# A change to a kernel

A Trainium2 kernel in raw Bass. Each change is traced through the code before it is run; then its result is given, and at the end why.

## The inputs

From the reference program:

~~~python
kernel_name = 'mk_gnn_preln_d4_gnn_r8_f8f24a'
~~~

The reference program's inputs, by name, type and shape:

~~~text
x: float32 [6250, 64]
src: int32 [206250]
dst: int32 [206250]
edge_attr_5: float32 [206250, 5]
edge_attr_64: float32 [206250, 64]
edge_weight: float32 [206250]
L0_gnn_W1: float32 [64, 64]
L0_gnn_b1: float32 [64]
L0_gnn_W2: float32 [64, 64]
L0_gnn_b2: float32 [64]
L0_gnn_W3: float32 [64, 64]
L0_gnn_b3: float32 [64]
L1_gnn_W1: float32 [64, 64]
L1_gnn_b1: float32 [64]
L1_gnn_W2: float32 [64, 64]
L1_gnn_b2: float32 [64]
L2_gnn_Wh: float32 [64, 64]
L2_gnn_bh: float32 [64]
L2_gnn_Wm: float32 [64, 64]
L2_gnn_bm: float32 [64]
L2_gnn_We: float32 [192, 64]
L2_gnn_be: float32 [64]
L2_gnn_Wl: float32 [64, 64]
L2_gnn_r1_W1: float32 [64, 64]
L2_gnn_r1_b1: float32 [64]
L2_gnn_r1_W2: float32 [64, 64]
L2_gnn_r1_b2: float32 [64]
L2_gnn_r2_W1: float32 [64, 64]
L2_gnn_r2_b1: float32 [64]
L2_gnn_r2_W2: float32 [64, 64]
L2_gnn_r2_b2: float32 [64]
L2_gnn_r3_W1: float32 [64, 64]
L2_gnn_r3_b1: float32 [64]
L2_gnn_r3_W2: float32 [64, 64]
L2_gnn_r3_b2: float32 [64]
L3_gnn_W_lin: float32 [64, 128]
L3_gnn_b_lin: float32 [128]
L3_gnn_W_edge: float32 [5, 128]
L3_gnn_b_edge: float32 [128]
L3_gnn_att: float32 [1, 2, 128]
L3_gnn_bias: float32 [64]
~~~

## The kernel

This version passes the check below. Parts that the changes do not touch are left out, as marked.

~~~python
from contextlib import ExitStack
import concourse.bass as bass
from concourse import mybir
F32 = mybir.dt.float32
BF16 = mybir.dt.bfloat16
F16 = mybir.dt.float16
I32 = mybir.dt.int32
ALU = mybir.AluOpType
ACT = mybir.ActivationFunctionType
AX = mybir.AxisListType
P = 128
D = 64
N = 6250
E = 206250
NH = -(-N // P)
NP = NH * P
# ... lines 17 to 31 left out
RD = 2
# ... lines 33 to 37 left out
CH = 4
CHUNKS = [(c, min(CH, NH - c)) for c in range(0, NH, CH)]
NCH = len(CHUNKS)
LA = HEADS * D + HEADS * NB5 + HEADS
# ... lines 42 to 47 left out
TAIL = LA - HEADS * D
MS, ND = 256, 512
NBS, NBD = -(-NP // MS), -(-NP // ND)
NCELL = NBS * NBD
K1 = NCELL + 1
UT = 2
NU = -(-((E + NCELL * UT * P) // (UT * P)) // 4) * 4
NUB = -(-(NU + 1) // P)
NT = NU * UT
ASLOTS = NT * P
BLK = MS // P * ND
PAD_S = 300.0
DIG = 3
assert BC % (2 * U) == 0 and BC + DIG <= P
BIGPOS = float(1 << 26)
PART = 5
FULL = NBD - 1
# ... lines 65 to 73 stand in the diff
        self.eng, self.sem, self.n, self.base = eng, sem, 0, None
    def __call__(self, ins):
        ins.then_inc(self.sem, 1)
        self.n += 1
        self.eng.wait_ge(self.sem, self.n if self.base is None else self.base + self.n)
def build(nc, a, out):
    ctx = ExitStack()
    with ctx:
        def sb(name, shape, dt=F32):
            return ctx.enter_context(nc.sbuf_tensor(name, shape, dt))
        def sem(name):
            return ctx.enter_context(nc.semaphore(name))
        rec_a = nc.dram_tensor("rec_a", (ASLOTS, RD), F32).ap()
        unit_cell = nc.dram_tensor("unit_cell", (P, NUB), F32).ap()
        adj = nc.dram_tensor("adj", (NCELL + 4, P, BLK), F32).ap()
# ... lines 89 to 92 left out
        ident = sb("ident", [P, P])
# ... lines 94 to 122 left out
        tail_ring = [arena[:, r * PART * BLK:r * PART * BLK + 13 * P].rearrange("p (c x) -> p c x", c=13) for r in range(4)]
        a_ring4 = [arena[:, r * PART * BLK:(r + 1) * PART * BLK].rearrange("p (c x) -> p c x", c=PART) for r in range(4)]
# ... lines 125 to 156 left out
        dinv = sb("dinv", [P, NH])
# ... lines 158 to 160 left out
        hs = sb("hs", [P, NH, D])
        acc = sb("acc", [P, NH, D])
# ... lines 163 to 165 left out
        gat = sb("gat", [P, 2, U, HEADS * D])
# ... lines 167 to 172 left out
        attr_t = sb("attr_t", [D, U * P])
        pay = sb("pay", [P, 2, U, RW])
        a5 = sb("a5", [P, 2, U, NB5])
        gat_flat = gat[:].rearrange("p q u d -> p (q u d)")
        oh_flat = onehot[:].rearrange("p q u l -> p (q u l)")
        oh16 = onehot[:].rearrange("p q u l -> p (q u l)").bitcast(BF16)
        bh_hi = oh16[:, 0:2 * U * NH].rearrange("p (q u h) -> p q u h", q=2, u=U)
        bh_lo = oh16[:, 2 * U * P:4 * U * P].rearrange("p (q u l) -> p q u l", q=2, u=U)
        zero_bf = sb("zero_bf", [P, ND // P * D], BF16)
        tile_iota = oh_flat[:, 0:TT]
# ... lines 183 to 188 stand in the diff
        h16 = h[:].rearrange("p h d -> p (h d)").bitcast(BF16)
        counts = h16[:, 0:NB * K1].rearrange("p (b k) -> p b k", b=NB)
        gat16 = gat_flat.bitcast(BF16)
        block_cnt = hs[:].rearrange("p h d -> p (h d)")[0:NB, 1024 + 5 * K1:1024 + 6 * K1]
        digits = gat16[0:NB, 0:DIG * K1].rearrange("p (g k) -> p g k", g=DIG)
        base_i = gat_flat[0:NB, 2 * K1:3 * K1].bitcast(I32)
        part_i = gat_flat[0:NB, 3 * K1:4 * K1].bitcast(I32)
        acc16 = acc[:].rearrange("p h d -> p (h d)").bitcast(F16)
        cell_oh = acc16[:, 0:2 * U * K1].rearrange("p (q j k) -> p q j k", q=2, j=U)
        s_oh = acc16[:, 0:2 * UT * MS].rearrange("p (q t s) -> p q t s", q=2, t=UT)
        d_oh = acc16[:, 2 * UT * MS:2 * UT * (MS + ND)].rearrange("p (q t s) -> p q t s", q=2, t=UT)
        stage = [gat_flat[:, 0:BLK], gat_flat[:, BLK:2 * BLK], oh_flat[:, 0:BLK], oh_flat[:, BLK:2 * BLK]]
        masked = hs[:].rearrange("p h d -> p (h d)")[:, 0:HEADS * U * P].rearrange("p (h u l) -> p h u l", h=HEADS, u=U)
        penalty = acc[:].rearrange("p h d -> p (h d)")[:, 0:U * P].rearrange("p (u l) -> p u l", u=U)
        wrow = acc[:].rearrange("p h d -> p (h d)")[:, U * P:U * P + U * LA].rearrange("p (u w) -> p u w", u=U)
# ... lines 204 to 211 stand in the diff
        for r in "123":
            for s in "12":
                mlp_name[f"r{r}_{s}"] = (f"r{r}_W{s}", f"r{r}_b{s}")
        w_mlp = {m: sb(f"w_{m}", [D, D]) for m in MLPS}
        b_mlp = {m: sb(f"b_{m}", [D, 1]) for m in MLPS}
# ... lines 217 to 222 left out
        att_bc = hs_flat[:, 0:o5].rearrange("p (h t d) -> p h t d", h=HEADS, t=2)
        we5_bc = hs_flat[:, o5:o6].rearrange("p (k h d) -> p k h d", k=NB5, h=HEADS)
        be5_bc = hs_flat[:, o6:o6 + HEADS * D].rearrange("p (h d) -> p h d", h=HEADS)
# ... lines 226 to 269 left out
        v_posa = sem("v_posa")
        d_taba = sem("d_taba")
        v_uoh = sem("v_uoh")
        p_unit = sem("p_unit")
        v_unit = sem("v_unit")
# ... lines 275 to 282 stand in the diff
        p_hist = sem("p_hist")
        p_hist_end = sem("p_hist_end")
        v_hist = sem("v_hist")
        p_deg = sem("p_deg")
        dve_ln = sem("dve_ln")
        act_ln = sem("act_ln")
        v_h = sem("v_h")
        n_tr = sem("n_tr")
        n_cp = sem("n_cp")
        n_mm = sem("n_mm")
        n_ev = sem("n_ev")
# ... lines 294 to 304 left out
        e_cp = [sem(f"e_cp{k}") for k in range(4)]
        e_mm = [sem(f"e_mm{k}") for k in range(4)]
        e_z = [sem(f"e_z{k}") for k in range(4)]
        e_fn = [sem(f"e_fn{k}") for k in range(4)]
        e_msg = [sem(f"e_msg{k}") for k in range(4)]
# ... lines 310 to 316 stand in the diff
        def run_ahead(eng, ahead, now, after=None):
            def group(i, q, more=True):
                now(i, q)
                if more:
# ... lines 321 to 324 left out
            with eng.Fori(0, TI - 1) as i:
# ... lines 326 to 329 left out
        def buckets(eng, t, i, q):
            word = eng.value_load(hi_row[t][0:1, bass.ds(i * 2 + q, 1)], min_val=0, max_val=(1 << 24) - 1)
# ... lines 332 to 338 left out
        def _(sp):
            for key, name in ((1, "src"), (0, "dst")):
# ... lines 341 to 347 left out
            sp.dma_start(rec_src.rearrange("(p g u) r -> p g (u r)", p=P, u=U),
                         pay[:, 0].rearrange("p u r -> p (u r)").unsqueeze(1).to_broadcast([P, TT // U, U * RW]))\
# ... lines 350 to 356 left out
            sp.dma_start(cell_bc, unit_cell.rearrange("(o p) b -> o (p b)", o=1).to_broadcast([P, P * NUB]))\
# ... lines 358 to 362 left out
            for r in range(4):
                sp.sem_inc(d_cell[r], 16)
            with sp.Fori(0, NU // 4) as i:
                for r in range(4):
                    hold(sp, v_unit, i * 4 + (r + 3))
                    cell = sp.value_load(target[:, bass.ds(i * 4 + r, 1)], min_val=0, max_val=NCELL + 3)
                    sp.dma_start(adj[bass.ds(cell, 1)].rearrange("o p x -> p (o x)"), stage[r]).then_inc(d_cell[r], 16)
            for r in range(4):
                sp.wait_ge(d_cell[r], 16 + NU // 4 * 16)
            for q in range(2):
                sp.wait_ge(d_scat[1][q], EI * 16 * U)
            sp.dma_start(tabs[1][:, 0:TT, :], rec_src.rearrange("(p t) r -> p t r", p=P)[:, :, 0:RD]).then_inc(d_tab, 16)
            by_dst = adj[0:NCELL].rearrange("(s d) p x -> p d s x", d=NBD)
            for k in range(5):
# ... lines 377 to 385 stand in the diff
                    sp.dma_start(tail_ring[n][:, 0:m], by_dst[:, FULL, s0:s0 + m, half * ND:half * ND + P]).then_inc(d_adj[n], 16)
            def store_table(stage_, table, tile):
                sp.wait_ge(n_ev, NCH * (stage_ + 1))
                sp.dma_start(nodes_rows(table), tile).then_inc(d_table, 16)
            rec = rec_src.rearrange("(p t) r -> p t r", p=P)
            def load_pay(k, i, q):
                sp.dma_start(pay[:, q], rec[:, bass.ds(i * (2 * U) + q * U, U), :]).then_inc(d_pay[k][q], 16)
            def load_all_pay(k):
# ... lines 394 to 397 left out
                with sp.Fori(1, TI) as i:
# ... lines 399 to 401 left out
            for k in range(2):
                store_table(EV_PQ + k, q_table[k], acc[:])
                load_all_pay(k)
            sp.wait_ge(n_ev, NCH * (EV_ATT + 1))
            sp.dma_start(nodes_rows(h_table), proj[:, :, 0:HEADS * D]).then_inc(d_table, 16)
# ... lines 407 to 413 stand in the diff
        @block.gpsimd
        def _(pool):
            nc.gpsimd.memset(ident[:], 0.0).then_inc(s_const, 1)
            nc.gpsimd.memset(ones[:], 1.0).then_inc(s_const, 1)
# ... lines 418 to 422 left out
            nc.gpsimd.iota(iota16[:], [[1, ND]], base=0, channel_multiplier=0,
# ... lines 424 to 427 left out
            nc.gpsimd.affine_select(out=ident[:], in_=ident[:], compare_op=ALU.not_equal, fill=1.0,
# ... lines 429 to 435 left out
            for key, table in ((0, rec_a), (1, rec_src)):
                with pool.Fori(0, EI) as i:
                    for q in range(2):
                        hold(pool, a_ring[key], i * 2 + (q + 1))
                        for u in range(U):
                            src = gat64[q][:, u, 0:RD] if key == 0 else pay[:, q, u, :]
                            nc.gpsimd.indirect_dma_start(
                                table, bass.IndirectOffsetOnAxis(ring_i[:, q, u:u + 1], 0), src, None,
# ... lines 444 to 446 left out
            def gather_pass(k, table, tables_stored, rows):
                pool.wait_ge(d_table, tables_stored)
                with pool.Fori(0, TI) as i:
                    for q in range(2):
                        hold(pool, e_idx[k], i * 2 + (q + 1))
                        for u in range(U):
                            nc.gpsimd.indirect_dma_start(
                                rows[q][:, u, :], None, table,
                                bass.IndirectOffsetOnAxis(ring_i[:, q, u:u + 1], 0)).then_inc(d_gat[k][q], 16)
# ... lines 456 to 460 left out
        def _(act):
            def load(dst, src):
                act.dma_start(dst, src).then_inc(s_w, 16)
                loads[0] += 1
# ... lines 465 to 472 stand in the diff
                load(b_mlp[m][:], a["L2_gnn_" + bn].rearrange("(d o) -> d o", o=1))
            load(w_pq[:, 0:D], a["L2_gnn_We"][0:D, :])
            load(w_pq[:, D:2 * D], a["L2_gnn_We"][D:2 * D, :])
            load(w_ew[:, 0:D], a["L2_gnn_We"][2 * D:3 * D, :])
            load(w_ew[:, D:2 * D], a["L2_gnn_Wl"])
            load(be_bc[:], row(a["L2_gnn_be"]).to_broadcast([P, D]))
            load(w_ha[:, 0:HEADS * D], a["L3_gnn_W_lin"])
            load(b_ha[:, 0:HEADS * D], row(a["L3_gnn_b_lin"]).to_broadcast([P, HEADS * D]))
            load(hs_flat[:, 0:o5],
                 a["L3_gnn_att"].rearrange("o h d -> o (h d)").to_broadcast([P, HEADS * 2 * D]))
            load(hs_flat[:, o5:o6],
                 a["L3_gnn_W_edge"].rearrange("(o k) d -> o (k d)", o=1).to_broadcast([P, NB5 * HEADS * D]))
            load(hs_flat[:, o6:o6 + HEADS * D], row(a["L3_gnn_b_edge"]).to_broadcast([P, HEADS * D]))
            for hd in range(HEADS):
                load(w_tail[hd * NB5:(hd + 1) * NB5, :], a["L3_gnn_W_edge"][:, hd * D:(hd + 1) * D])
            load(w_tail[2 * NB5:2 * NB5 + 2, :], a["L3_gnn_b_edge"].rearrange("(h d) -> h d", h=HEADS))
            load(bias_bc[:], row(a["L3_gnn_bias"]).to_broadcast([P, D]))
            assert loads[0] == W_LOADS, loads[0]
            def fill_pair(i, q):
                cols = bass.ds(i * (2 * U) + q * U, U)
                act.copy(ring_i[:, q, :], pos_a[:, cols])
                act.copy(gat64[q][:, :, 0], s_in[:, cols])
                act.copy(gat64[q][:, :, 1], d_in[:, cols]).then_inc(a_ring[0], 1)
            def fill_pairs():
# ... lines 497 to 499 left out
                with act.Fori(1, EI) as i:
# ... lines 501 to 506 left out
            def load_attr(i, q):
                g = i * (2 * U) + q * U
                act.dma_start(pay[:, q, :, 8:RW], at64[:, bass.ds(g, U), :]).then_inc(d_attr[q], 16)
                act.dma_start(a5[:, q], at5[:, bass.ds(g, U), :]).then_inc(d_attr[q], 16)
            def fill_record(i, q):
                cols = bass.ds(i * (2 * U) + q * U, U)
# ... lines 513 to 515 left out
                act.copy(pay[:, q, :, 2:2 + NB5], a5[:, q]).then_inc(a_ring[1], 1)
            def fill_records():
# ... lines 518 to 525 left out
                with act.Fori(1, EI) as i:
# ... lines 527 to 531 left out
            def root(n):
                act.wait_ge(dve_ln, n + 1)
                act.activation(stat[:], stat2[:], ACT.Sqrt).then_inc(act_ln, 1)
            def node_copies(tr, ev, dst, rows):
                for c, (_, n) in enumerate(CHUNKS):
                    act.wait_ge(n_tr, NCH * tr + c + 1)
                    if c >= 2:
                        act.wait_ge(n_mm, NCH * ev + c - 1)
                    act.copy(dst[0:rows, c % 2, 0:n * P], bank[c % 2][0:rows, 0:n * P]).then_inc(n_cp, 1)
            with act.Fori(0, NB) as b:
                hold(act, p_cnt, b * (BC // U) + (BC // U + 2))
                act.copy(counts[0:BC, bass.ds(b, 1), :], bank[0][0:BC, 0:K1].unsqueeze(1)).then_inc(a_cnt, 1)
            fill_pairs()
# ... lines 545 to 555 stand in the diff
                act.wait_ge(n_tr, NCH * TR_L2 + c + 1)
                act.copy(FT[0][:, c0_ * P:(c0_ + n) * P], bank[c % 2][0:D, 0:n * P]).then_inc(n_cp, 1)
            def layer_act(j, m, dst):
                for c, (c0_, n) in enumerate(CHUNKS):
                    act.wait_ge(f_mm, NCH * j + c + 1)
                    act.activation(dst[:, c0_ * P:(c0_ + n) * P], bank[2 + c % 2][0:D, 0:n * P], ACT.Silu,
                                   bias=b_mlp[m][:, 0:1]).then_inc(f_act, 1)
            def propagate_act(k):
                def copies(i, q):
                    hold(act, e_tr[k], i * 2 + (q + 1))
                    for b in range(2):
                        act.copy(onehot_t[:, b * 512:(b + 1) * 512], bank[b][:])
                        last = act.copy(attr_t[:, b * 512:(b + 1) * 512], bank[2 + b][0:D, :])
# ... lines 569 to 585 left out
            with act.Fori(0, TI) as i:
                for q in range(2):
                    hold(act, e_tr[2], i * 2 + (q + 1))
                    act.copy(onehot_t[:, 0:512], bank[0][:])
                    act.copy(onehot_t[:, 512:1024], bank[1][:]).then_inc(e_cp[2], 1)
            def copies(i, q):
                hold(act, e_tr[3], i * 2 + (q + 1))
                act.copy(onehot_t[:, 0:512], bank[0][:])
                act.copy(onehot_t[:, 512:1024], bank[1][:]).then_inc(e_cp[3], 1)
# ... lines 595 to 600 left out
        def _(pe):
            mm = nc.tensor.matmul
            pe.wait_ge(s_const, 8)
            pe.sem_inc(a_cnt, 1)
# ... lines 605 to 619 left out
            mm(bank[2][0:1, 0:K1], ones[0:NB, 0:1], block_cnt, start=True, stop=True).then_inc(p_total, 1)
            pe.wait_ge(v_start, 1)
            mm(bank[3][0:NB, 0:K1], tri[0:NB, 0:NB], block_cnt, start=True, stop=False)
            mm(bank[3][0:NB, 0:K1], ones[0:1, 0:NB], start_pos[:], start=False, stop=True).then_inc(p_bases, 1)
            pe.wait_ge(d_digits, 16 * DIG)
            with pe.Fori(0, NB) as b:
                for c in range(BC):
# ... lines 627 to 630 left out
                    mm(bank[j][:, 0:K1], earlier[0:BC + DIG, c:c + 1].to_broadcast([BC + DIG, P]),
                       counts[0:BC + DIG, bass.ds(b, 1), :].rearrange("p o k -> p (o k)"), start=False, stop=True).then_inc(p_rk, 1)
            pe.wait_ge(v_sel, CE + U)
            for key in (1,):
                pe.wait_ge(v_l[2 * key], NH)
                mm(bank[0][:, 0:NH], tri[:], cnt[:], start=True, stop=True)
                mm(bank[1][:, 0:NH], ones[:], cnt[:], start=True, stop=True).then_inc(p_base, 1)
# ... lines 638 to 642 left out
            for key in range(2):
# ... lines 644 to 652 left out
                mm(bank[6][0:NH, 0:P], zero_bf[:, 0:NH], zero_bf[:, 0:P], start=False, stop=True)\
                    .then_inc(p_hist_end, 1)
                pe.wait_ge(v_hist, key + 1)
                nc.tensor.transpose(bank[7][:, 0:NH], hist_sb[:], ident[0:NH, 0:NH]).then_inc(p_deg, 1)
            mm(bank[0][:, 0:K1], ones[0:1, :], start_u[:], start=True, stop=True).then_inc(p_units, 1)
            pe.wait_ge(s_w, 16 * W_LOADS)
            def transposes(tr, wait_h, src=h, width=D):
                def chunk(c):
                    c0_, n = CHUNKS[c]
                    if c == 0:
                        pe.wait_ge(v_h, wait_h)
                    if c >= 2:
                        pe.wait_ge(n_cp, NCH * tr + c - 1)
                    for j in range(n):
                        last = nc.tensor.transpose(bank[c % 2][0:width, j * P:(j + 1) * P], src[:, c0_ + j, :], ident[:])
                    last.then_inc(n_tr, 1)
                return chunk
            def project(ev, lhs, weights, width, tr=None, chunk=None):
                if chunk:
                    chunk(0)
                for c, (_, n) in enumerate(CHUNKS):
                    if chunk:
                        if c + 1 < NCH:
                            chunk(c + 1)
                        pe.wait_ge(n_cp, NCH * tr + c + 1)
                    if c >= 2:
                        pe.wait_ge(n_ev, NCH * ev + c - 1)
                    for j in range(n):
# ... lines 681 to 714 stand in the diff
                        pe.wait_ge(v_uoh, i * 2 + (q + 1))
                        pe.wait_ge(v_unit, i * 2 + (q + 1))
                        for half in range(2):
                            for t in range(UT):
                                last = mm(bank[2 * q + half][:, 0:ND], s_oh[:, q, t, half * P:(half + 1) * P], d_oh[:, q, t, :],
                                          start=t == 0, stop=t == UT - 1)
                        last.then_inc(p_unit, 1)
# ... lines 722 to 734 stand in the diff
                pe.wait_ge(ready, value)
                for c, (c0_, n) in enumerate(CHUNKS):
                    if c >= 2:
                        pe.wait_ge(f_act, NCH * j + c - 1)
                    mm(bank[2 + c % 2][0:D, 0:n * P], w_mlp[m][:], src[:, c0_ * P:(c0_ + n) * P],
                       start=True, stop=True).then_inc(f_mm, 1)
            def propagate(k):
                e = 5 + k
                def transposed(i, q):
                    pe.wait_ge(e_oh[e], i * 2 + (q + 1))
                    pe.wait_ge(d_pay[k][q], i * 16 + 16)
                    for u in range(U):
                        nc.tensor.transpose(bank[u // 4][:, u % 4 * P:(u % 4 + 1) * P], onehot[:, q, u, :], ident[:])
                        last = nc.tensor.transpose(bank[2 + u // 4][0:D, u % 4 * P:(u % 4 + 1) * P],
                                                   pay[:, q, u, 8:RW], ident[:])
                    last.then_inc(e_tr[k], 1)
                def products(i, q):
                    his = buckets(pe, 1, i, q)
                    pe.wait_ge(e_cp[k], i * 2 + (q + 1))
                    for u in range(U):
                        at = attr_t[:, u * P:(u + 1) * P]
                        mm(bank[5][:, u * D:(u + 1) * D], at, w_ew[:, D:2 * D], start=True, stop=True)
                        mm(bank[4][:, u * D:(u + 1) * D], at, w_ew[:, 0:D], start=True, stop=False)
                        last = mm(bank[4][:, u * D:(u + 1) * D], onehot_t[:, u * P:(u + 1) * P],
                                  hs_flat[:, bass.ds(his[u // 2] * D, D)], start=False, stop=True)
                    last.then_inc(e_mm[k], 1)
                def sums(i, q):
                    pe.wait_ge(e_msg[k], i * 2 + (q + 1))
                    for u in range(U):
                        last = mm(bank[6 + q][:, u // 2 * D:(u // 2 + 1) * D], onehot[:, q, u, :], msg[:, u, :],
                                  start=u % 2 == 0, stop=u % 2 == 1)
                    last.then_inc(e_out[e], 1)
                run_ahead(pe, transposed, products, sums)
            def ft(c, j):
                return FT[1][:, (c * CH + j) * P:(c * CH + j + 1) * P]
            layer_pe(0, "h", FT[0], n_cp, NCH * (TR_L2 + 1))
# ... lines 771 to 777 stand in the diff
            layer_pe(2, "r1_2", FT[2], f_act, NCH * 2)
            layer_pe(3, "m", FT[1], f_res, NCH)
            layer_pe(4, "r2_1", FT[1], f_res, NCH * 2)
            layer_pe(5, "r2_2", FT[2], f_act, NCH * 5)
            layer_pe(6, "r3_1", FT[1], f_res, NCH * 3)
            layer_pe(7, "r3_2", FT[2], f_act, NCH * 7)
            pe.wait_ge(f_res, NCH * 4)
            project(EV_PQ + 1, ft, w_pq[:], 2 * D)
            for c, (c0_, n) in enumerate(CHUNKS):
                if c >= 2:
                    pe.wait_ge(n_cp, NCH * TR_BACK + c - 1)
                for j in range(n):
                    last = nc.tensor.transpose(bank[c % 2][:, j * D:(j + 1) * D], ft(c, j), ident[0:D, 0:D])
                last.then_inc(n_tr, 1)
# ... lines 792 to 798 stand in the diff
                last.then_inc(e_tr[k], 1)
            def look_up(k, i, q, table):
                his = buckets(pe, 1, i, q)
                pe.wait_ge(e_cp[k], i * 2 + (q + 1))
                for u in range(U):
                    last = mm(bank[7][:, u * HEADS:(u + 1) * HEADS], onehot_t[:, u * P:(u + 1) * P],
                              table[:, bass.ds(his[u // 2] * HEADS, HEADS)], start=True, stop=True)
# ... lines 806 to 809 left out
            def masked_transposes(i, q):
                pe.wait_ge(e_msg[2], i * 2 + (q + 1))
                for u in range(U):
                    for hd in range(HEADS):
                        o = (2 * hd + u % 2) * P
                        last = nc.tensor.transpose(bank[2 + u // 2][:, o:o + P], masked[:, hd, u, :], ident[:])
# ... lines 816 to 820 left out
            def weighted_sums(i, q):
                pe.wait_ge(e_msg[3], i * 2 + (q + 1))
                for u in range(U):
                    o = u // 2 % 2 * LAS
                    last = mm(bank[2 + u // 4][:, o:o + LA], onehot[:, q, u, :], wrow[:, u, :],
                              start=u % 2 == 0, stop=u % 2 == 1)
                last.then_inc(e_out[8], 1)
# ... lines 828 to 834 stand in the diff
            do = Chain(dve, v_ch)
            def wide(ap, width):
                return ap.unsqueeze(2).to_broadcast([P, ap.shape[1], width])
            do(v.memset(tab_a[:, :, 1], 0.0))
# ... lines 839 to 841 left out
            do(v.memset(zero_bf[:], 0.0))
            do(v.memset(zeros_nh[:], 0.0))
            dve.wait_ge(s_const, 8)
            do(v.tensor_tensor(not_first[:], ones[:, 0:1], ident[:, 0:1], ALU.subtract))
# ... lines 846 to 857 left out
            do(v.scalar_tensor_tensor(cell_f, s_blk, float(NBD), d_blk, ALU.mult, ALU.add))
# ... lines 859 to 868 left out
            def rank_cells():
                dve.sem_inc(p_cnt, 2)
# ... lines 871 to 889 left out
                v.tensor_scalar(start_pos[:, 0:NCELL], start_u[:, 0:NCELL], float(UT * P), None, ALU.mult).then_inc(v_start, 1)
# ... lines 891 to 898 left out
                v.tensor_scalar(digits[:, 2, :], base_i, 65536.0, None, ALU.mult).then_inc(v_digits, 1)
# ... lines 900 to 907 left out
                def places(b, g):
# ... lines 909 to 912 left out
                    v.scalar_tensor_tensor(pos_a[:, bass.ds(b * BC + (g - 1) * U, 2 * U)], pos16_p[:], float(NT), pos16_i[:],
                                           ALU.mult, ALU.add).then_inc(v_posa, 1)
                dve.sem_inc(v_sel, U)
# ... lines 916 to 925 left out
            def rank(key):
# ... lines 927 to 957 left out
                with dve.Fori(0, NH) as b:
# ... lines 959 to 961 left out
                    dve.sem_inc(s_passed, 1)
# ... lines 963 to 970 left out
            def histogram(key):
                base = 2 * EI * key
                def group(i, q):
                    cols = bass.ds(i * (2 * U) + q * U, U)
                    v.tensor_tensor(bh_hi[:, q], iota_hi[:].unsqueeze(1).to_broadcast([P, U, NH]),
                                    wide(hi_f[key][:, cols], NH), ALU.is_equal)
                    v.tensor_tensor(bh_lo[:, q], iota_lo[:].unsqueeze(1).to_broadcast([P, U, P]),
                                    wide(lo_f[key][:, cols], P), ALU.is_equal).then_inc(v_oh, 1)
# ... lines 979 to 990 left out
            def map_units():
# ... lines 992 to 1006 left out
                v.tensor_copy(target[:, 0:NU], cell_bc[0:1, 0:NU]).then_inc(v_target, 1)
# ... lines 1008 to 1015 left out
            def norm_relu(n):
# ... lines 1017 to 1021 left out
                v.tensor_scalar(stat2[:], stat2[:], 1.0 / D, LN_EPS, ALU.mult, ALU.add).then_inc(dve_ln, 1)
# ... lines 1023 to 1025 left out
                v.tensor_scalar(h[:], h[:], 0.0, None, ALU.max).then_inc(v_h, 1)
            def feed_indices(k, t, i, q):
                g = i * (2 * U) + q * U
                v.tensor_copy(ring_i[:, q, :], tabs[t][:, bass.ds(g, U), 0]).then_inc(e_idx[k], 1)
            def feed_onehot(k, t, i, q):
                g = i * (2 * U) + q * U
                v.tensor_tensor(onehot[:, q], iota_lo[:].unsqueeze(1).to_broadcast([P, U, P]),
                                wide(tabs[t][:, bass.ds(g, U), 1], P), ALU.is_equal).then_inc(e_oh[k], 1)
            def edge_pass(k, t, sums, width, product=None):
# ... lines 1035 to 1038 left out
                with dve.Fori(0, TI) as i:
                    adds.base, adds.n = i * (2 * PAIRS), 0
                    for q in range(2):
# ... lines 1042 to 1045 left out
                        dve.sem_inc(s_passed, 1)
# ... lines 1047 to 1052 left out
            dve.wait_ge(s_w, 16 * W_LOADS)
# ... lines 1054 to 1065 left out
            for f in range(NB5):
                do(v.tensor_tensor(both, we5_bc[:, f], att_bc[:, :, 1, :], ALU.mult))
# ... lines 1068 to 1070 left out
            def unit_hot(i, r):
                q = r % 2
                for t in range(UT):
                    v.tensor_scalar(s_oh[:, q, t, :], iota16[:, 0:MS], tab_a[:, bass.ds(i * (4 * UT) + (r * UT + t), 1), 0],
                                    None, ALU.is_equal)
                    last = v.tensor_scalar(d_oh[:, q, t, :], iota16[:], tab_a[:, bass.ds(i * (4 * UT) + (r * UT + t), 1), 1],
                                           None, ALU.is_equal)
                last.then_inc(v_uoh, 1)
            def build_adjacency():
                do(v.memset(stage[3], 0.0))
                dve.sem_inc(v_unit, 2)
                dve.wait_ge(d_taba, 16)
                unit_hot(0, 0)
                with dve.Fori(0, NU // 4) as i:
                    for r in range(4):
# ... lines 1086 to 1089 left out
                        dve.wait_ge(d_cell[r], i * 16 + 16)
                        dve.wait_ge(v_unit, i * 4 + (r + 2))
                        for half in range(2):
                            cols = slice(half * ND, (half + 1) * ND)
                            last = v.scalar_tensor_tensor(stage[r][:, cols], stage[(r + 3) % 4][:, cols],
# ... lines 1095 to 1101 stand in the diff
                    v.tensor_tensor(hs[:, c0_:c0_ + n, :],
# ... lines 1103 to 1129 stand in the diff
                for c, (c0_, n) in enumerate(CHUNKS):
                    dve.wait_ge(n_mm, NCH * (EV_PQ + k) + c + 1)
                    pq = bank[2 + c % 2][:, 0:n * 2 * D].rearrange("p (h d) -> p h d", d=2 * D)
                    do(v.tensor_tensor(hs[:, c0_:c0_ + n, :], pq[:, :, 0:D],
                                       be_bc[:].unsqueeze(1).to_broadcast([P, n, D]), ALU.add))
                    v.tensor_copy(acc[:, c0_:c0_ + n, :], pq[:, :, D:2 * D]).then_inc(n_ev, 1)
                if k == 1:
                    for c, (c0_, n) in enumerate(CHUNKS):
                        dve.wait_ge(n_tr, NCH * TR_BACK + c + 1)
                        xs = x[:, c0_:c0_ + n, :]
                        v.tensor_tensor(xs, xs, bank[c % 2][:, 0:n * D].rearrange("p (h d) -> p h d", d=D), ALU.add)\
                            .then_inc(n_cp, 1)
                dve.wait_ge(d_table, 16 * (1 + k))
                do(v.memset(acc[:], 0.0))
                dve.wait_ge(d_tab, 16)
                def product(i, q):
# ... lines 1146 to 1151 left out
                    v.tensor_tensor(msg, msg, bank[5][:].rearrange("p (u d) -> p u d", d=D), ALU.mult)\
                        .then_inc(e_msg[k], 1)
                edge_pass(5 + k, 1, (acc_flat, psum_rows), D, product)
            def residual(j, n, other):
                for c, (c0_, m) in enumerate(CHUNKS):
                    dve.wait_ge(f_act, NCH * j + c + 1)
                    cols = slice(c0_ * P, (c0_ + m) * P)
                    v.tensor_tensor(FT[1][:, cols], FT[1][:, cols], other[:, cols], ALU.add).then_inc(f_res, 1)
            propagate(0)
            v.tensor_tensor(h[:], acc[:], wide(mean_w[:], D), ALU.mult).then_inc(v_h, 1)
            for c, (c0_, n) in enumerate(CHUNKS):
                dve.wait_ge(n_tr, NCH * TR_MEAN + c + 1)
                cols = slice(c0_ * P, (c0_ + n) * P)
                v.tensor_tensor(FT[1][:, cols], FT[1][:, cols], bank[c % 2][0:D, 0:n * P], ALU.add).then_inc(n_cp, 1)
# ... lines 1166 to 1171 left out
            dve.wait_ge(n_cp, NCH * (TR_BACK + 1))
            do(v.tensor_tensor(x[:], x[:], acc[:], ALU.add))
            norm_relu(3)
            for c, (c0_, n) in enumerate(CHUNKS):
                dve.wait_ge(n_mm, NCH * EV_ATT + c + 1)
# ... lines 1177 to 1183 left out
                last.then_inc(n_ev, 1)
            dve.wait_ge(n_ev, NCH * (EV_ATT + 1))
# ... lines 1186 to 1192 left out
            with dve.Fori(0, TI) as i:
                adds.base, adds.n = i * (2 * PAIRS), 0
                steps.base, steps.n = i * (2 * SC), 0
                for q in range(2):
# ... lines 1197 to 1210 left out
                    v.tensor_tensor(masked[:, 1], penalty, wide(sc6[:, :, 1], P), ALU.add).then_inc(e_msg[2], 1)
                    dve.wait_ge(e_msg[2], g + 1)
                    dve.sem_inc(s_passed, 1)
# ... lines 1214 to 1249 left out
            sums = acc_a.rearrange("p (h w) -> p h w", w=LA)
# ... lines 1251 to 1260 left out
            v.tensor_tensor(t, t, rden[:], ALU.mult).then_inc(v_h, 1)
            for c, (c0_, n) in enumerate(CHUNKS):
                dve.wait_ge(n_mm, NCH * EV_TAIL + c + 1)
                xs = x[:, c0_:c0_ + n, :]
                v.tensor_tensor(xs, xs, bank[2 + c % 2][:, 0:n * D].rearrange("p (h d) -> p h d", d=D), ALU.add)\
                    .then_inc(n_ev, 1)
            dve.wait_ge(n_ev, NCH * (EV_TAIL + 1))
            v.tensor_tensor(x[:], x[:], bias_bc[:].unsqueeze(1).to_broadcast([P, NH, D]), ALU.add).then_inc(v_h, 1)
# ... lines 1269 to 1287 left out
~~~

## The check

Each version is built for the chip and then run in the instruction-level simulator with its race detector on. The run must end, and the outputs must be finite and agree with the reference within bounds. A version can fail by a data race, a semaphore race, a deadlock, NaN or inf, wrong values, a read of memory that it has not written, or a refusal by the build. The simulator fills memory that was never written with NaN and refuses most reads of bytes that still belong to an earlier tile. The race detector takes semaphore waits and drains, with what follows from them, as order. Queue order serves between TensorE's matmuls and transposes, except in the row-tile case below; on another engine it does not order a compute instruction's write after an earlier compute instruction's read, whatever the distance. It also counts as data races, when nothing orders them, two engines on one PSUM bank and 32-partition quadrant, reads included; two matmuls from different row tiles of one tiling mode into one bank and quadrant; and two Pool instructions in which different Q7 cores both read or both write the same 16 partitions, the cores being counted from each operand's start partition. A wait on an engine's compute instruction covers its earlier compute instructions. Most reads of SBUF or PSUM bytes last written under another tensor's name are refused, padding included.

## Change 1, to the kernel above

~~~diff
--- before.py
+++ after.py
@@ -65,9 +65,10 @@
 TAILS = [(0, 0, 13), (0, 13, 12), (1, 0, 13), (1, 13, 11)]
 PARTS = FULL * PART + len(TAILS)
 LASTSUB = (NP - FULL * ND) // P
+DUOS = FULL // 2
 assert LASTSUB == 1 and NH == 2 * NBS - 1
 assert NBS == PART * 5 and FULL % 4 == 0 and PARTS % 4 == 0
-TR_L2, TR_MEAN, TR_BACK, TR_ATT, TR_TAIL = 5, 6, 7, 8, 9
+TR_L2, TR_MEAN, TR_BACK, TR_ATT, TR_TAIL = 4, 5, 6, 7, 8
 EV_PQ, EV_ATT, EV_TAIL = 5, 7, 8
 class Chain:
     def __init__(self, eng, sem):
@@ -183,6 +184,11 @@
         junk = [onehot_t[:, n * ND:n * ND + K1] for n in range(2)]
         hT = attr_t[:].rearrange("d (q n) -> d q n", q=2)
         tail_t = onehot_t[0:TAIL, :].rearrange("d (q n) -> d q n", q=2)
+        halves = lambda t, n: t[n * D:(n + 1) * D]
+        out_t = acc[:].rearrange("p h d -> p (h d)")[:, 0:DUOS * ND]
+        out_tail = attr_t[:, 0:P]
+        dinv_t = [(gat_flat if n < 4 else oh_flat)[:, n % 4 * ND:(n % 4 + 1) * ND] for n in range(DUOS)]
+        dinv_tail = oh_flat[0:D, 2 * ND:2 * ND + P]
         zed, msg = [gat[:, q].rearrange("p u d -> p (u d)")[:, U * D:2 * U * D].rearrange("p (u d) -> p u d", u=U)
                     for q in range(2)]
         row_of = lambda n, dt=F32: hs[:].rearrange("p h d -> p (h d)")[0:1, 1024 + n * K1:1024 + (n + 1) * K1].bitcast(dt)
@@ -204,8 +210,8 @@
         hs_flat = hs[:].rearrange("p h d -> p (h d)")
         acc_flat = acc[:].rearrange("p h d -> p (h d)")
         bank = [ctx.enter_context(nc.psum_tensor(f"bank{n}", [P, 512], F32)) for n in range(8)]
-        w_conv = [sb(f"w_conv{k}", [D, D]) for k in range(5)]
-        b_conv = [sb(f"b_conv{k}", [P, D]) for k in range(5)]
+        w_conv = [sb(f"w_conv{k}", [2 * D, D]) for k in range(5)]
+        b_conv = [sb(f"b_conv{k}", [2 * D, 1]) for k in range(5)]
         CONVS = ["L0_gnn_W1", "L0_gnn_W2", "L0_gnn_W3", "L1_gnn_W1", "L1_gnn_W2"]
         MLPS = ["h", "r1_1", "r1_2", "m", "r2_1", "r2_2", "r3_1", "r3_2"]
         mlp_name = {"h": ("Wh", "bh"), "m": ("Wm", "bm")}
@@ -275,8 +281,10 @@
         d_cell = [sem(f"d_cell{r}") for r in range(4)]
         d_adj = [sem(f"d_adj{r}") for r in range(4)]
         e_part = sem("e_part")
-        e_chunk = sem("e_chunk")
-        v_chunk = sem("v_chunk")
+        p_dinv = sem("p_dinv")
+        a_dinv = sem("a_dinv")
+        e_scaled = sem("e_scaled")
+        a_out = sem("a_out")
         d_attr = [sem(f"d_attr{q}") for q in range(2)]
         d_tab = sem("d_tab")
         v_oh = sem("v_oh")
@@ -310,7 +318,7 @@
         d_pay = [[sem(f"d_pay{k}{q}") for q in range(2)] for k in range(4)]
         e_v = [sem(f"e_v{k}") for k in range(2)]
         d_out = sem("d_out")
-        W_LOADS = 2 * len(CONVS) + 2 * len(MLPS) + 14
+        W_LOADS = 4 * len(CONVS) + 2 * len(MLPS) + 14
         def hold(eng, s, value):
             eng.wait_ge(s, value)
             eng.sem_inc(s_passed, 1)
@@ -377,9 +385,9 @@
                 with sp.Fori(0, FULL // 4) as i:
                     for n in range(4 * PART):
                         sp.wait_ge(e_part, i * (4 * PART) + (k * PARTS + n + 1))
-                        s0 = n % PART * PART
+                        s0 = n % (2 * PART) // 2 * PART
                         sp.dma_start(a_ring4[n % 4],
-                                     by_dst[:, bass.ds(i * 4 + n // PART, 1), s0:s0 + PART, :].rearrange("p o s x -> p (o s) x"))\
+                                     by_dst[:, bass.ds(i * 4 + (n // (2 * PART) * 2 + n % 2), 1), s0:s0 + PART, :].rearrange("p o s x -> p (o s) x"))\
                             .then_inc(d_adj[n % 4], 16)
                 for n, (half, s0, m) in enumerate(TAILS):
                     sp.wait_ge(e_part, k * PARTS + FULL * PART + n + 1)
@@ -407,7 +415,7 @@
             sp.dma_start(nodes_rows(aj_table), proj[:, :, HEADS * D + HEADS:PW]).then_inc(d_table, 16)
             load_all_pay(2)
             load_all_pay(3)
-            sp.wait_ge(v_h, 10)
+            sp.wait_ge(v_h, 7)
             sp.dma_start(out[0:(NH - 1) * P, :].rearrange("(h l) d -> l h d", l=P), x[:, 0:NH - 1, :]).then_inc(d_out, 16)
             sp.dma_start(out[(NH - 1) * P:N, :], x[0:LAST, NH - 1, :]).then_inc(d_out, 16)
             sp.wait_ge(d_out, 32)
@@ -465,8 +473,9 @@
             loads = [0]
             row = lambda v: v.rearrange("(o d) -> o d", o=1)
             for k, name in enumerate(CONVS):
-                load(w_conv[k][:], a[name])
-                load(b_conv[k][:], row(a[name.replace("W", "b")]).to_broadcast([P, D]))
+                for n in range(2):
+                    load(halves(w_conv[k], n), a[name])
+                    load(halves(b_conv[k], n), a[name.replace("W", "b")].rearrange("(d o) -> d o", o=1))
             for m in MLPS:
                 wn, bn = mlp_name[m]
                 load(w_mlp[m][:], a["L2_gnn_" + wn])
@@ -545,11 +554,27 @@
             root(0)
             root(1)
             node_copies(0, 0, hT, D)
+            for n in range(DUOS):
+                act.wait_ge(p_dinv, n + 1)
+                act.copy(dinv_t[n], bank[n % 2][:]).then_inc(a_dinv, 1)
+            act.wait_ge(p_dinv, DUOS + 1)
+            act.copy(dinv_tail, bank[2][0:D, 0:P]).then_inc(a_dinv, 1)
+            def outputs(k):
+                fn = ACT.Identity if k in (2, 4) else ACT.Relu
+                for n in range(DUOS):
+                    act.wait_ge(e_scaled, k * (DUOS + 1) + n + 1)
+                    cols = out_t[:, n * ND:(n + 1) * ND]
+                    act.activation(cols, cols, fn, bias=b_conv[k][:, 0:1]).then_inc(a_out, 1)
+                act.wait_ge(e_scaled, (k + 1) * (DUOS + 1))
+                act.activation(out_tail, out_tail, fn, bias=b_conv[k][0:D, 0:1]).then_inc(a_out, 1)
             fill_records()
-            for k in range(1, 5):
-                if k == 3:
-                    root(2)
-                node_copies(k, k, hT, D)
+            outputs(0)
+            outputs(1)
+            outputs(2)
+            root(2)
+            node_copies(2, 3, hT, D)
+            outputs(3)
+            outputs(4)
             root(3)
             act.wait_ge(s_w, 16 * W_LOADS)
             for c, (c0_, n) in enumerate(CHUNKS):
@@ -681,34 +706,76 @@
                         b, o = bank[2 + c % 2], j * width
                         if o + width > 512:
                             b, o = bank[4 + c % 2], 0
-                        last = mm(b[:, o:o + width], lhs(c, j), weights, start=True, stop=True)
+                        last = mm(b[:, o:o + width], lhs(c, j), weights(c) if callable(weights) else weights, start=True, stop=True)
                     last.then_inc(n_mm, 1)
+            def spread_dinv():
+                for c, (c0_, n) in enumerate(CHUNKS):
+                    duo, half = c // 2, c % 2
+                    if c >= 4 and half == 0:
+                        pe.wait_ge(a_dinv, duo - 1 if duo < DUOS else DUOS)
+                    b = bank[duo % 2] if duo < DUOS else bank[2]
+                    for j in range(n):
+                        last = mm(halves(b, half)[:, j * P:(j + 1) * P], dinv[:, c0_ + j:c0_ + j + 1].to_broadcast([P, D]), ident[:],
+                                  start=True, stop=True)
+                    if half or duo == DUOS:
+                        last.then_inc(p_dinv, 1)
             def conv(k):
-                def tile(slot, cell, half, b):
-                    return a_ring4[slot][:, cell, half * ND + b * P:half * ND + (b + 1) * P]
-                with pe.Fori(0, FULL // 4) as i:
-                    for c in range(4):
-                        pe.wait_ge(v_chunk, i * 4 + (k * NBD + c + 1))
-                        sums = bank[6 + c % 2][:, 0:ND // P * D]
-                        mm(sums, zero_bf[:, 0:P], zero_bf[:], start=True, stop=False)
-                        for n in range(c * PART, (c + 1) * PART):
-                            pe.wait_ge(d_adj[n % 4], i * (PART * 16) + (k * (PARTS // 4) + n // 4 + 1) * 16)
-                            for cell in range(PART):
-                                for half in range(2):
-                                    m = (n % PART * PART + cell) * 2 + half
-                                    for b in range(ND // P if m < NH else 0):
-                                        last = mm(sums[:, b * D:(b + 1) * D], tile(n % 4, cell, half, b), hs[:, m, :],
-                                                  start=False, stop=False)
-                            if n < (c + 1) * PART - 1:
-                                last.then_inc(e_part, 1)
-                        mm(sums, zero_bf[:, 0:P], zero_bf[:], start=False, stop=True).then_inc(e_part, 1)
-                pe.wait_ge(v_chunk, k * NBD + FULL + 1)
+                for duo in range(DUOS):
+                    sums = [halves(bank[6 + duo % 2], n) for n in range(2)]
+                    seq = k * (DUOS + 1) + duo
+                    if seq >= 2:
+                        pe.wait_ge(e_scaled, seq - 1 if duo >= 2 else k * (DUOS + 1))
+                    for part in range(PART):
+                        g = duo * 2 * PART + part * 2
+                        for n in range(2):
+                            pe.wait_ge(d_adj[(g + n) % 4], 16 * (k * (PARTS // 4) + (g + n) // 4 + 1))
+                        for cell in range(PART):
+                            for half in range(2):
+                                m = (part * PART + cell) * 2 + half
+                                if m < NH:
+                                    last = [mm(sums[n], hs[:, m, :], a_ring4[(g + n) % 4][:, cell, half * ND:(half + 1) * ND],
+                                               start=m == 0, stop=False) for n in range(2)]
+                        if part < PART - 1:
+                            for n in range(2):
+                                last[n].then_inc(e_part, 1)
+                    for j in range(ND // P):
+                        for n in range(2):
+                            last[n] = mm(sums[n][:, j * P:(j + 1) * P], hs[:, (duo * 2 + n) * (ND // P) + j, :], ident[:],
+                                         start=False, stop=j == ND // P - 1)
+                    for n in range(2):
+                        last[n].then_inc(e_part, 1)
+                pe.wait_ge(e_scaled, k * (DUOS + 1) + DUOS - 1)
+                sums = bank[6][0:D, 0:P]
                 for n, (half, s0, cells) in enumerate(TAILS):
                     pe.wait_ge(d_adj[n], (k + 1) * (PARTS // 4) * 16)
                     for cell in range(cells):
-                        last = mm(bank[6][:, 0:D], tail_ring[n][:, cell, :], hs[:, (s0 + cell) * 2 + half, :],
-                                  start=n == 0 and cell == 0, stop=n == len(TAILS) - 1 and cell == cells - 1)
-                    last.then_inc(e_part, 1)
+                        last = mm(sums, hs[:, (s0 + cell) * 2 + half, :], tail_ring[n][:, cell, :], start=n == 0 and cell == 0, stop=False)
+                    if n < len(TAILS) - 1:
+                        last.then_inc(e_part, 1)
+                mm(sums, hs[:, NH - 1, :], ident[:], start=False, stop=True).then_inc(e_part, 1)
+            def out_chunk(c, j):
+                if c == 2 * DUOS:
+                    return out_tail
+                return halves(out_t, c % 2)[:, c // 2 * ND + j * P:c // 2 * ND + (j + 1) * P]
+            def project_out(k):
+                for c, (_, n) in enumerate(CHUNKS):
+                    if c % 2 == 0:
+                        pe.wait_ge(a_out, (k - 1) * (DUOS + 1) + c // 2 + 1)
+                    if c >= 2:
+                        pe.wait_ge(n_ev, NCH * k + c - 1)
+                    for j in range(n):
+                        last = mm(bank[2 + c % 2][:, j * D:(j + 1) * D], out_chunk(c, j), halves(w_conv[k], c % 2), start=True, stop=True)
+                    last.then_inc(n_mm, 1)
+            def back(k, tr):
+                for c, (_, n) in enumerate(CHUNKS):
+                    if c % 2 == 0:
+                        pe.wait_ge(a_out, k * (DUOS + 1) + c // 2 + 1)
+                    if c >= 2:
+                        pe.wait_ge(n_cp, NCH * tr + c - 1)
+                    for j in range(n):
+                        o = c % 2 * D
+                        last = nc.tensor.transpose(bank[c % 2][:, j * D:(j + 1) * D], out_chunk(c, j), ident[o:o + D, o:o + D])
+                    last.then_inc(n_tr, 1)
             def build_adjacency():
                 with pe.Fori(0, NU // 2) as i:
                     for q in range(2):
@@ -722,13 +789,21 @@
             pe.sem_inc(p_unit, 1)
             pe.sem_inc(e_part, 4)
             for k in range(5):
-                project(k, lambda c, j: hT[:, c % 2, j * P:(j + 1) * P], w_conv[k][:], D,
-                        tr=k, chunk=transposes(k, k + 1))
+                if k in (0, 3):
+                    tr = 0 if k == 0 else 2
+                    project(k, lambda c, j: hT[:, c % 2, j * P:(j + 1) * P], w_conv[k][0:D, :], D,
+                            tr=tr, chunk=transposes(tr, 1 if k == 0 else 2))
+                else:
+                    project_out(k)
                 pe.wait_ge(n_ev, NCH * (k + 1))
                 if k == 0:
+                    spread_dinv()
+                    pe.wait_ge(a_dinv, DUOS + 1)
                     build_adjacency()
                 conv(k)
-            chunk = transposes(TR_L2, 6)
+                if k in (2, 4):
+                    back(k, 1 if k == 2 else 3)
+            chunk = transposes(TR_L2, 3)
             for c in range(NCH):
                 chunk(c)
             def layer_pe(j, m, src, ready, value):
@@ -771,7 +846,7 @@
             pe.wait_ge(f_act, NCH)
             project(EV_PQ, ft, w_pq[:], 2 * D)
             propagate(0)
-            chunk = transposes(TR_MEAN, 7)
+            chunk = transposes(TR_MEAN, 4)
             for c in range(NCH):
                 chunk(c)
             layer_pe(1, "r1_1", FT[1], n_cp, NCH * (TR_MEAN + 1))
@@ -792,7 +867,7 @@
             pe.wait_ge(n_cp, NCH * (TR_BACK + 1))
             propagate(1)
             project(EV_ATT, lambda c, j: hT[:, c % 2, j * P:(j + 1) * P], w_ha[:], PW,
-                    tr=TR_ATT, chunk=transposes(TR_ATT, 8))
+                    tr=TR_ATT, chunk=transposes(TR_ATT, 5))
             def onehot_transposes(k, q):
                 for u in range(U):
                     last = nc.tensor.transpose(bank[u // 4][:, u % 4 * P:(u % 4 + 1) * P], onehot[:, q, u, :], ident[:])
@@ -828,7 +903,7 @@
             run_ahead(pe, sum_transposes, lambda i, q: look_up(3, i, q, smax), weighted_sums)
             tails = acc_a.rearrange("p (h w) -> p h w", w=LA)[:, :, HEADS * D:LA]
             project(EV_TAIL, lambda c, j: tail_t[:, c % 2, j * P:(j + 1) * P], w_tail[:], D,
-                    tr=TR_TAIL, chunk=transposes(TR_TAIL, 9, src=tails, width=TAIL))
+                    tr=TR_TAIL, chunk=transposes(TR_TAIL, 6, src=tails, width=TAIL))
         @block.vector
         def _(dve):
             v = nc.vector
@@ -1095,7 +1170,6 @@
                                                           not_new[:, bass.ds(i * 4 + r, 1)], bank[2 * q + half][:, 0:ND],
                                                           ALU.mult, ALU.add)
                         last.then_inc(v_unit, 1)
-            dve.sem_inc(v_chunk, 2)
             for k in range(5):
                 for c, (c0_, n) in enumerate(CHUNKS):
                     dve.wait_ge(n_mm, NCH * k + c + 1)
@@ -1103,27 +1177,23 @@
                                     bank[2 + c % 2][:, 0:n * D].rearrange("p (h d) -> p h d", d=D),
                                     wide(dinv[:, c0_:c0_ + n], D), ALU.mult).then_inc(n_ev, 1)
                 if k == 0:
+                    dve.wait_ge(a_dinv, DUOS + 1)
                     build_adjacency()
                     do(v.memset(tabs[1][:, TT:TX, 0], 0.0))
                     do(v.memset(tabs[1][:, TT:TX, 1], PAD_LO))
-                dve.wait_ge(n_ev, NCH * (k + 1))
-                with dve.Fori(0, FULL // 4) as i:
-                    for c in range(4):
-                        dve.wait_ge(e_part, i * (4 * PART) + (4 + k * PARTS + (c + 1) * PART))
-                        cols = bass.ds(i * (4 * ND // P * D) + c * (ND // P * D), ND // P * D)
-                        v.tensor_tensor(acc_flat[:, cols], bank[6 + c % 2][:, 0:ND // P * D], hs_flat[:, cols], ALU.add)\
-                            .then_inc(v_chunk, 1)
+                for duo in range(DUOS):
+                    dve.wait_ge(e_part, 4 + k * PARTS + (duo + 1) * 2 * PART)
+                    v.tensor_tensor(out_t[:, duo * ND:(duo + 1) * ND], bank[6 + duo % 2][:], dinv_t[duo], ALU.mult).then_inc(e_scaled, 1)
                 dve.wait_ge(e_part, 4 + (k + 1) * PARTS)
-                cols = slice(FULL * (ND // P) * D, NH * D)
-                v.tensor_tensor(acc_flat[:, cols], bank[6][:, 0:LASTSUB * D], hs_flat[:, cols], ALU.add).then_inc(v_chunk, 1)
-                dve.wait_ge(v_chunk, 2 + (k + 1) * NBD)
-                do(v.tensor_tensor(acc[:], acc[:], wide(dinv[:], D), ALU.mult))
-                do(v.tensor_tensor(acc[:], acc[:], b_conv[k][:].unsqueeze(1).to_broadcast([P, NH, D]), ALU.add))
+                v.tensor_tensor(out_tail, bank[6][0:D, 0:P], dinv_tail, ALU.mult).then_inc(e_scaled, 1)
                 if k in (2, 4):
-                    do(v.tensor_tensor(x[:], x[:], acc[:], ALU.add))
+                    for c, (c0_, n) in enumerate(CHUNKS):
+                        dve.wait_ge(n_tr, NCH * (1 if k == 2 else 3) + c + 1)
+                        xs = x[:, c0_:c0_ + n, :]
+                        v.tensor_tensor(xs, xs, bank[c % 2][:, 0:n * D].rearrange("p (h d) -> p h d", d=D), ALU.add)\
+                            .then_inc(n_cp, 1)
+                    dve.wait_ge(n_cp, NCH * (2 if k == 2 else 4))
                     norm_relu(1 if k == 2 else 2)
-                else:
-                    v.tensor_scalar(h[:], acc[:], 0.0, None, ALU.max).then_inc(v_h, 1)
             def propagate(k):
                 if k:
                     dve.wait_ge(d_table, 16)
~~~

### Trace

1. The diff in order.
- Constants: DUOS = 12 // 2 = 6 and renumbered TR_ stages.
- New views: `out_t` (acc), `out_tail` (attr_t), `dinv_t` (gat_flat, oh_flat), `dinv_tail` (oh_flat), `halves`.
- `w_conv` and `b_conv` become 2*D partitions high.
- Semaphores: e_chunk and v_chunk go; p_dinv, a_dinv, e_scaled and a_out come. W_LOADS becomes 4 per conv.
- SP: adjacency parts load interleaved over two destination blocks, and the final v_h wait becomes 7.
- ACT: doubled loads, dinv copies, `outputs(k)`, fewer node copies.
- PE: `spread_dinv`, transposed `conv`, `project_out`, `back`, new stage numbers.
- DVE: wait on a_dinv, then `build_adjacency()`, then scaling by `dinv_t`, and x updates from banks 0 and 1.

2. Sizes: NH = 49, CHUNKS has 13 entries (NCH = 13, the last with one block), BLK = 2*512 = 1024, NBD = 13, FULL = 12, PARTS = 64. `out_t` takes 3072 of acc's 3136 columns. Loads: 20 + 16 + 14 = 50. Per conv there are two halves times two loads, which is 4, so the count agrees.

3. Ring order. SP trip n loads block `i * 4 + (n // (2 * PART) * 2 + n % 2)` with s0 = `n % (2 * PART) // 2 * PART`. n = 0,1 give blocks 0,1 at s0 0; n = 9 gives block 1 at s0 20; n = 10 gives block 2 at s0 0, slot 2. PE has g = duo*10 + part*2, so duo 1 part 0 is g = 10, slot 2, block 2. The last, duo 5 part 4, is g = 58 and 59, slots 2 and 3. The orders agree.

4. Counts. PE waits `16 * (k * (PARTS // 4) + (g + n) // 4 + 1)`; each slot gets 15 full loads plus one tail, 16 per k. e_part rises by 10 per duo, and the tails give 3 plus one from the final identity matmul, so 64. Load N waits for N + 1 with an initial 4, which means part N - 4 is consumed. The ring closes without a deadlock, and a slot's d_adj wait has passed before that slot's next DMA is issued.

5. Could the transposed accumulation lose a partial sum? `start=m == 0` covers all 512 columns for each half. The halves are partitions 0-63 and 64-127 of one bank, and the Trainium skill's PSUM page says zero regions go by bank and quadrant, so neither half clears the other. Both use all 128 contraction rows, so they are column tiles. The identity matmuls add hs transposed. m = 49 is skipped and `last` keeps m = 48 until it is replaced. The sum is the transpose of the old one.

6. Banks 6 and 7: for duo >= 2, PE waits e_scaled >= seq - 1, the scaling of duo - 2. For duo 0 and 1 of a later k it waits k*7, everything before. The tail waits k*7 + 5, which is duo 4's scaling and frees bank 6. DVE reads bank 6 or 7 only after `4 + k * PARTS + (duo + 1) * 2 * PART`. No conflict is left.

7. `spread_dinv`: duo 2 waits a_dinv 1, duo 5 waits 4, the tail waits 6. For block b the product is dinv[:, b] broadcast to 64 columns, transposed, times ident: 64 rows each holding dinv along the free axis. ACT copies bank n % 2 into `dinv_t[n]`. The values are right at that moment.

8. Do those bytes live until the scaling? `dinv_t` for n = 0..3 is `gat_flat[:, 0:2048]`; for n = 4,5 it is `oh_flat[:, 0:1024]`; `dinv_tail` is `oh_flat[0:D, 1024:1152]`. The adjacency staging is `stage = [gat_flat[:, 0:BLK], gat_flat[:, BLK:2 * BLK], oh_flat[:, 0:BLK], oh_flat[:, BLK:2 * BLK]]`. These are the same columns: stage[0] holds dinv_t 0 and 1, stage[1] holds 2 and 3, stage[2] holds 4 and 5, and stage[3] covers the tail.

9. Which comes first? PE runs `spread_dinv()`, `pe.wait_ge(a_dinv, DUOS + 1)`, `build_adjacency()`. DVE runs `dve.wait_ge(a_dinv, DUOS + 1)` and then `build_adjacency()`. So all seven copies land before the build. The build starts with `do(v.memset(stage[3], 0.0))`, and each r then writes both halves of `stage[r][:, cols]` from the previous stage times not_new plus a PSUM unit product. NU is at least 206250/256, over 800, so every stage is rewritten about 200 times or more.

10. Does anything restore the vectors? ACT's only `dinv_t` writes precede `fill_records()`; its printed lines write pay. No printed PE or DVE line after the build repeats the spread. DVE then computes `v.tensor_tensor(out_t[...], bank[6 + duo % 2][:], dinv_t[duo], ALU.mult)`. At k = 0, duo 0 this multiplies the sums by the last contents of a stage-0 half, small adjacency edge counts and mostly zeros, in place of 1/sqrt(degree). All five convolutions use these factors, and `dinv_tail` reads stage[3] likewise.

11. Is this met as a race or a refused read instead? The a_dinv wait orders ACT's write before DVE's overwrite. The later reader is DVE, and its own `v_unit` waits, with the `v_ch` waits of the two memsets after the build, give the order. The SP loads from stage to adj only read. The bytes keep their names gat and onehot, and they are written and finite. The fault is therefore silent until values are compared.

12. An earlier race on gat? ACT's `dinv_t` write moves use of gat ahead of the d_taba wait; indirect DMAs of rec_a read `gat64`, whose definition is left out, as are the lines placing SP's d_scat wait and DVE's map_units. No printed line shows a missing order.

13. Remaining places. `out_tail` shares attr_t with hT: ACT's next hT write waits for n_tr past `back(2)`, so PE's reads are done. `out_t` is rewritten by DVE only after e_part from a conv that PE issues after `project_out`. `project_out` and `back` use rows 64-127 for odd c with banks 3 and 1, and even c with banks 2 and 0, so within these two functions two row tiles do not meet in a bank. Operand starts match (weight halves and `ident[o:o + D, o:o + D]`). v_h counts, norm 0 to 2, mean, norm 3, t and final, give 7. n_tr stages 0 to 3 follow in order, with back at 1 and 3.

14. Weighing: the overwrite of `dinv_t` by the adjacency stages is certain on every schedule and gives finite numbers. A race on gat against hidden scatters is only possible. The forecast is that the run ends and the output differs widely from the reference.

Verdict before the run: it gives wrong values (chance of passing: 4 in 100).

### Result

The version failed with a data race.

~~~text
RaceCondition: Single-core race (core 0)
WRITE(gat) without proper synchronization with prior op READ(gat) that updates d_scat00 to 12944, but this WRITE only waited on d_scat00 >= 12928. The prior op is SDMA packets on SWDGE queue 0 (qPoolDynamic) engines 0,1,2,3,4,5,6,7,8,9,10,11,12,13,14,15 (#1616 on engine 0).
Prior Instruction I-1273 :  PL DMACopy out=[dt.float32@rec_a_set:[[2, 289792], [1, 2]]] in=[dt.float32@gat_set:[[2048, 128], [1, 2]], dt.int32@ring_i_set:[[16, 128], [1, 1]], R[Pool_val_289791_1271]] queue=qPoolDynamic mode=Copy oob_is_err=False cce_op=AluOpType.bypass single_packet=False ant_dge_precooked=False  update:S[d_scat00]+=16
Current Instruction I-1840 : ACT TensorCopy wait:S[p_dinv]>=1 out=[dt.float32@gat_set:[[2048, 128], [1, 512]]] in=[dt.float32@bank0_set:[[512, 128], [1, 512]]]  update:S[a_dinv]++1
~~~

## Trying a fix

ACT's `act.copy(dinv_t[n], bank[n % 2][:])` writes `gat`, having waited on d_scat00 only to 12928. The Pool DMA that reads `gat` into rec_a brings it to 12944, one scatter of 16 later. `fill_pairs()` needs only ring room, and `p_dinv` says nothing of the last scatters. The added placement of `dinv_t` in `gat_flat` set this off. Steps 8 to 10 name a second fault on the same bytes: `build_adjacency()` overwrites the vectors. One move cures both: spread after the build. PE must first wait for `v_unit` at NU + 2, since DVE reads banks 0 to 3, and ACT for all four `d_cell` at 16 + NU // 4 * 16, since SP's DMAs read the stages. A scatter wait alone would leave the overwrite.

~~~diff
--- before.py
+++ after.py
@@ -555,9 +555,4 @@
             root(1)
             node_copies(0, 0, hT, D)
-            for n in range(DUOS):
-                act.wait_ge(p_dinv, n + 1)
-                act.copy(dinv_t[n], bank[n % 2][:]).then_inc(a_dinv, 1)
-            act.wait_ge(p_dinv, DUOS + 1)
-            act.copy(dinv_tail, bank[2][0:D, 0:P]).then_inc(a_dinv, 1)
             def outputs(k):
                 fn = ACT.Identity if k in (2, 4) else ACT.Relu
@@ -569,4 +564,11 @@
                 act.activation(out_tail, out_tail, fn, bias=b_conv[k][0:D, 0:1]).then_inc(a_out, 1)
             fill_records()
+            for r in range(4):
+                act.wait_ge(d_cell[r], 16 + NU // 4 * 16)
+            for n in range(DUOS):
+                act.wait_ge(p_dinv, n + 1)
+                act.copy(dinv_t[n], bank[n % 2][:]).then_inc(a_dinv, 1)
+            act.wait_ge(p_dinv, DUOS + 1)
+            act.copy(dinv_tail, bank[2][0:D, 0:P]).then_inc(a_dinv, 1)
             outputs(0)
             outputs(1)
@@ -798,7 +800,8 @@
                 pe.wait_ge(n_ev, NCH * (k + 1))
                 if k == 0:
+                    build_adjacency()
+                    pe.wait_ge(v_unit, NU + 2)
                     spread_dinv()
                     pe.wait_ge(a_dinv, DUOS + 1)
-                    build_adjacency()
                 conv(k)
                 if k in (2, 4):
@@ -1178,8 +1181,8 @@
                                     wide(dinv[:, c0_:c0_ + n], D), ALU.mult).then_inc(n_ev, 1)
                 if k == 0:
-                    dve.wait_ge(a_dinv, DUOS + 1)
                     build_adjacency()
                     do(v.memset(tabs[1][:, TT:TX, 0], 0.0))
                     do(v.memset(tabs[1][:, TT:TX, 1], PAD_LO))
+                    dve.wait_ge(a_dinv, DUOS + 1)
                 for duo in range(DUOS):
                     dve.wait_ge(e_part, 4 + k * PARTS + (duo + 1) * 2 * PART)
~~~

The copies now follow the whole build. The scatters' reads likely reach ACT through `d_taba`, `v_unit` and `p_dinv`, as they already had to precede DVE's stage writes. Nothing printed rewrites the vectors before the last scaling. No wait cycle shows, because the build needs nothing from ACT after `fill_records()`. The counts NU + 2 and 16 + NU // 4 * 16 are final values. The main risk is a second fault in the untested transposed convolutions, or in a left-out line that uses `gat` or `onehot`. Chance of passing: 77 in 100.

The patched version passed the check.

The patched version passed, so the race is gone and the counts hold; it was not run on a chip. The patch cures the fault, and the vectors now outlive the build, though no run isolated the overwrite or any hunk. The spread and its copies ran wholly before the build in change 1 and run wholly after it now. PE's `a_dinv` wait before `conv(0)` looks spare, since that conv writes banks 6 and 7. That `fill_pairs()` needs only ring room is a guess at left-out lines.

## Why change 1 failed

The rule comes from the check: a compute engine's write into bytes that an earlier DMA reads needs a wait or a drain, its own or one it inherits, that covers that DMA's completion. In the kernel before the change, the first stage write into `gat` came after `dve.wait_ge(d_taba, 16)`. That load likely follows the scatters; its issue is left out.

A chip would be exposed too: the Trainium skill's DMA page gives only the full completion semaphore as proof. A late source read would scatter dinv values as records (not run).

The trace in hindsight. Step 12 found the exact place, "ACT's `dinv_t` write moves use of gat ahead of the d_taba wait", and closed it with "No printed line shows a missing order". That reverses the burden: a race needs no line that shows it, only the lack of one that orders the pair. ACT's printed waits between `fill_pairs()` and the copy are on `dve_ln`, `n_tr`, `n_mm` and `p_dinv`, none on the last scatters.

The overwrite of steps 8 to 10 is real by the code, though no run reached it. The patched version does not have it, since `spread_dinv()` follows the build. Step 14 ranked it first and called the race "only possible", although the copy comes before the overwrite.

To carry over. When a new write reuses a buffer that asynchronous DMAs read as source, name the wait on their last completions that the writing engine inherits. If the write moves ahead of the wait that used to guard the buffer, count the semaphore up to the last group, not just the ring refills.
